# Pacing of the second head's preparation steps inside the first head's units, in the expert stage

A Trainium2 kernel in raw Bass, reviewed for correctness before it was run.

## The reference

~~~python
import numpy as np
import jax
import jax.numpy as jnp
def _softmax(x, axis=-1):
    return jax.nn.softmax(x, axis=axis)
def _gelu(x):
    return jax.nn.gelu(x, approximate=True)
def _silu(x):
    return jax.nn.silu(x)
def _sigmoid(x):
    return jax.nn.sigmoid(x)
def _layernorm(x, axis=-1, eps=1e-05):
    m = jnp.mean(x, axis=axis, keepdims=True)
    v = jnp.var(x, axis=axis, keepdims=True)
    return (x - m) / jnp.sqrt(v + eps)
def _scatter_add(tgt, idx, src, axis=0):
    return tgt.at[idx].add(src)
def _segment_sum(src, seg, n):
    return jax.ops.segment_sum(src, seg, n)
kernel_name = 'mk_decoder_preln_d1_seqx_r2_f2cef7'
def setup_inputs(seed: int=0):
    np.random.seed(seed)
    _w = jnp.asarray
    def _rec_inputs():
        import jax
        import jax.numpy as jnp
        _rk = jax.random.key(seed)
        x = -0.0002928 + 1 * jax.random.normal(jax.random.fold_in(_rk, 1), (8, 224, 512), jnp.float32)
        _lenS = 224 - jax.random.randint(jax.random.fold_in(_rk, 7), (8,), 0, max(1, 224 // 4) + 1, jnp.int32)
        _lenS2 = 750 - jax.random.randint(jax.random.fold_in(_rk, 8), (8,), 0, max(1, 750 // 4) + 1, jnp.int32)
        _ctx_1024P = jax.random.normal(jax.random.fold_in(_rk, 11), (8, 16, 512), jnp.float32)
        _ctx_1024c = jax.random.dirichlet(jax.random.fold_in(_rk, 511), 0.3 * jnp.ones((16,), jnp.float32), (8, 750))
        _ctx_1024t = jnp.einsum('bsk,bkd->bsd', _ctx_1024c, _ctx_1024P)
        _ctx_1024t = _ctx_1024t * jax.lax.rsqrt(jnp.mean(jnp.square(_ctx_1024t)) + 1e-12) * 0.953939
        ctx_1024 = -1.39393e-06 + 0.999914 * (_ctx_1024t + 0.3 * jax.random.normal(jax.random.fold_in(_rk, 611), (8, 750, 512), jnp.float32))
        _validS = jnp.arange(224)[None, :] < _lenS[:, None]
        _validS2 = jnp.arange(750)[None, :] < _lenS2[:, None]
        _causal = jnp.tril(jnp.ones((224, 224), dtype=bool))
        mask_1x1xSxS2_fk0 = jnp.where(jnp.broadcast_to(_validS2[0:1, None, None, :], (1, 1, 224, 750)), 0.0, 1.0).astype(jnp.float32)
        return (x, ctx_1024, mask_1x1xSxS2_fk0)
    x, ctx_1024, mask_1x1xSxS2_fk0 = _rec_inputs()
    def _L0_attn_setup():
        import math
        import jax, jax.numpy as jnp
        import numpy as np
        B, T, C = (2, 1024, 512)
        H, N1, N2, N3 = (16, 6, 4, 6)
        HD = C // H
        def _rotary(T_, hd, dtype):
            inv_freq = 1.0 / 10000.0 ** (jnp.arange(0, hd, 2, dtype=jnp.float32) / hd)
            freqs = jnp.outer(jnp.arange(T_, dtype=jnp.float32), inv_freq)
            return (jnp.cos(freqs)[None, :, None, :].astype(dtype), jnp.sin(freqs)[None, :, None, :].astype(dtype))
        def _apply_rot(x, cos, sin):
            x1, x2 = (x[..., :x.shape[-1] // 2], x[..., x.shape[-1] // 2:])
            return jnp.concatenate([x1 * cos + x2 * sin, -x1 * sin + x2 * cos], axis=-1).astype(x.dtype)
        def _causal_bias(L, S, dtype):
            mask = jnp.triu(jnp.ones((L, S), bool), k=1)
            return jnp.where(mask, jnp.asarray(-jnp.inf, dtype), jnp.asarray(0.0, dtype))
        def _sdpa(q, k, v, scale):
            scores = jnp.einsum('bhtd,bhsd->bhts', q, k) * scale + _causal_bias(q.shape[-2], k.shape[-2], q.dtype)
            return jnp.einsum('bhts,bhsd->bhtd', jax.nn.softmax(scores, axis=-1), v)
        def _hyp_attn(q, k, v, curv):
            eps = 1e-06
            tq = jnp.sqrt(1.0 / curv + jnp.sum(q * q, axis=-1, keepdims=True))
            tk = jnp.sqrt(1.0 / curv + jnp.sum(k * k, axis=-1, keepdims=True))
            inner = jnp.einsum('bhtd,bhsd->bhts', q, k) - tq * jnp.swapaxes(tk, -1, -2)
            arg = jnp.maximum(-curv * inner, 1.0 + 1e-07)
            dis = jnp.sqrt(1.0 / curv) * jnp.arccosh(arg)
            scores = 1.0 / (eps + dis) + _causal_bias(q.shape[-2], k.shape[-2], q.dtype)
            return jnp.einsum('bhts,bhsd->bhtd', jax.nn.softmax(scores, axis=-1), v)
        key = jax.random.key(seed)
        k1, k2, k3 = jax.random.split(key, 3)
        return {'x': jax.random.normal(k1, (B, T, C), jnp.float32), 'qkv_w': jax.random.normal(k2, (3 * C, C), jnp.float32) * C ** (-0.5), 'proj_w': jax.random.normal(k3, (C, C), jnp.float32) * C ** (-0.5), 'proj_b': jnp.zeros((C,), jnp.float32), 'curvature': jnp.ones((1, N2, 1, 1), jnp.float32)}
    _L0_attn_all = _L0_attn_setup()
    _L0_attn_in = {k: v for k, v in _L0_attn_all.items() if k in ('qkv_w', 'proj_w', 'proj_b', 'curvature')}
    del _L0_attn_all
    def _L0_xattn_setup():
        import jax, jax.numpy as jnp
        import numpy as np
        B, T, E, H = (2, 1024, 512, 16)
        key = jax.random.key(seed)
        ks = jax.random.split(key, 8)
        std = 1.0 / np.sqrt(E)
        x = jax.random.normal(ks[0], (B, T, E), dtype=jnp.float32)
        y = jax.random.normal(ks[1], (B, T, E), dtype=jnp.float32)
        mask = jnp.tril(jnp.ones((T, T), dtype=jnp.float32))[None, None]
        Wq = jax.random.normal(ks[2], (E, E), dtype=jnp.float32) * std
        Wk = jax.random.normal(ks[3], (E, E), dtype=jnp.float32) * std
        Wv = jax.random.normal(ks[4], (E, E), dtype=jnp.float32) * std
        Wo = jax.random.normal(ks[5], (E, E), dtype=jnp.float32) * std
        bq = jnp.zeros((E,), jnp.float32)
        bk = jnp.zeros((E,), jnp.float32)
        bv = jnp.zeros((E,), jnp.float32)
        bo = jnp.zeros((E,), jnp.float32)
        return {'x': x, 'y': y, 'mask': mask, 'Wq': Wq, 'bq': bq, 'Wk': Wk, 'bk': bk, 'Wv': Wv, 'bv': bv, 'Wo': Wo, 'bo': bo, 'num_heads': H}
    _L0_xattn_all = _L0_xattn_setup()
    _L0_xattn_in = {k: v for k, v in _L0_xattn_all.items() if k in ('Wq', 'bq', 'Wk', 'bk', 'Wv', 'bv', 'Wo', 'bo')}
    del _L0_xattn_all
    def _L0_ffn_setup():
        import jax, jax.numpy as jnp
        import numpy as np
        H = 8
        KD = 128
        TOPK = 8
        NUM_KEYS = 128
        N_EXPERTS = NUM_KEYS * NUM_KEYS
        N_DIM = 512
        BN_EPS = 1e-05
        def gelu_new(x):
            c = jnp.sqrt(jnp.asarray(2.0 / jnp.pi, x.dtype))
            return 0.5 * x * (1.0 + jnp.tanh(c * (x + 0.044715 * x * x * x)))
        key = jax.random.key(seed)
        ks = jax.random.split(key, 5)
        b, s = (2, 512)
        x = jax.random.normal(ks[0], (b, s, N_DIM), dtype=jnp.float32)
        w_q = jax.random.normal(ks[1], (N_DIM, 2 * H * KD), dtype=jnp.float32) * 0.02
        bn_gamma = jnp.ones((2 * H * KD,), dtype=jnp.float32)
        bn_beta = jnp.zeros((2 * H * KD,), dtype=jnp.float32)
        keys = jax.random.normal(ks[2], (H, NUM_KEYS, 2, KD), dtype=jnp.float32) * 0.02
        down_embed = jax.random.normal(ks[3], (N_EXPERTS, N_DIM), dtype=jnp.float32) * 0.02
        up_embed = jax.random.normal(ks[4], (N_EXPERTS, N_DIM), dtype=jnp.float32) * 0.02
        return {'x': x, 'w_q': w_q, 'bn_gamma': bn_gamma, 'bn_beta': bn_beta, 'keys': keys, 'down_embed': down_embed, 'up_embed': up_embed}
    _L0_ffn_all = _L0_ffn_setup()
    _L0_ffn_in = {k: v for k, v in _L0_ffn_all.items() if k in ('w_q', 'bn_gamma', 'bn_beta', 'keys', 'down_embed', 'up_embed')}
    del _L0_ffn_all
    return {'x': x, 'ctx_1024': ctx_1024, 'mask_1x1xSxS2_fk0': mask_1x1xSxS2_fk0, 'L0_attn_qkv_w': _L0_attn_in['qkv_w'], 'L0_attn_proj_w': _L0_attn_in['proj_w'], 'L0_attn_proj_b': _L0_attn_in['proj_b'], 'L0_attn_curvature': _L0_attn_in['curvature'], 'L0_xattn_Wq': _L0_xattn_in['Wq'], 'L0_xattn_bq': _L0_xattn_in['bq'], 'L0_xattn_Wk': _L0_xattn_in['Wk'], 'L0_xattn_bk': _L0_xattn_in['bk'], 'L0_xattn_Wv': _L0_xattn_in['Wv'], 'L0_xattn_bv': _L0_xattn_in['bv'], 'L0_xattn_Wo': _L0_xattn_in['Wo'], 'L0_xattn_bo': _L0_xattn_in['bo'], 'L0_ffn_w_q': _L0_ffn_in['w_q'], 'L0_ffn_bn_gamma': _L0_ffn_in['bn_gamma'], 'L0_ffn_bn_beta': _L0_ffn_in['bn_beta'], 'L0_ffn_keys': _L0_ffn_in['keys'], 'L0_ffn_down_embed': _L0_ffn_in['down_embed'], 'L0_ffn_up_embed': _L0_ffn_in['up_embed']}
def reference(x, ctx_1024, mask_1x1xSxS2_fk0, L0_attn_qkv_w, L0_attn_proj_w, L0_attn_proj_b, L0_attn_curvature, L0_xattn_Wq, L0_xattn_bq, L0_xattn_Wk, L0_xattn_bk, L0_xattn_Wv, L0_xattn_bv, L0_xattn_Wo, L0_xattn_bo, L0_ffn_w_q, L0_ffn_bn_gamma, L0_ffn_bn_beta, L0_ffn_keys, L0_ffn_down_embed, L0_ffn_up_embed):
    import jax
    import jax.numpy as jnp
    def _L0_attn_ref(x, qkv_w, proj_w, proj_b, curvature):
        import math
        import jax, jax.numpy as jnp
        import numpy as np
        B, T, C = (2, 1024, 512)
        H, N1, N2, N3 = (16, 6, 4, 6)
        HD = C // H
        def _rotary(T_, hd, dtype):
            inv_freq = 1.0 / 10000.0 ** (jnp.arange(0, hd, 2, dtype=jnp.float32) / hd)
            freqs = jnp.outer(jnp.arange(T_, dtype=jnp.float32), inv_freq)
            return (jnp.cos(freqs)[None, :, None, :].astype(dtype), jnp.sin(freqs)[None, :, None, :].astype(dtype))
        def _apply_rot(x, cos, sin):
            x1, x2 = (x[..., :x.shape[-1] // 2], x[..., x.shape[-1] // 2:])
            return jnp.concatenate([x1 * cos + x2 * sin, -x1 * sin + x2 * cos], axis=-1).astype(x.dtype)
        def _causal_bias(L, S, dtype):
            mask = jnp.triu(jnp.ones((L, S), bool), k=1)
            return jnp.where(mask, jnp.asarray(-jnp.inf, dtype), jnp.asarray(0.0, dtype))
        def _sdpa(q, k, v, scale):
            scores = jnp.einsum('bhtd,bhsd->bhts', q, k) * scale + _causal_bias(q.shape[-2], k.shape[-2], q.dtype)
            return jnp.einsum('bhts,bhsd->bhtd', jax.nn.softmax(scores, axis=-1), v)
        def _hyp_attn(q, k, v, curv):
            eps = 1e-06
            tq = jnp.sqrt(1.0 / curv + jnp.sum(q * q, axis=-1, keepdims=True))
            tk = jnp.sqrt(1.0 / curv + jnp.sum(k * k, axis=-1, keepdims=True))
            inner = jnp.einsum('bhtd,bhsd->bhts', q, k) - tq * jnp.swapaxes(tk, -1, -2)
            arg = jnp.maximum(-curv * inner, 1.0 + 1e-07)
            dis = jnp.sqrt(1.0 / curv) * jnp.arccosh(arg)
            scores = 1.0 / (eps + dis) + _causal_bias(q.shape[-2], k.shape[-2], q.dtype)
            return jnp.einsum('bhts,bhsd->bhtd', jax.nn.softmax(scores, axis=-1), v)
        Bx, Tx, Cx = x.shape
        qkv = x @ qkv_w.T
        q, k, v = jnp.split(qkv, 3, axis=-1)
        q = q.reshape(Bx, Tx, H, HD)
        k = k.reshape(Bx, Tx, H, HD)
        v = v.reshape(Bx, Tx, H, HD)
        cos, sin = _rotary(Tx, HD, x.dtype)
        q = _apply_rot(q, cos, sin)
        k = _apply_rot(k, cos, sin)
        q, k, v = (jnp.swapaxes(t, 1, 2) for t in (q, k, v))
        outs = []
        outs.append(_sdpa(q[:, :N1], k[:, :N1], v[:, :N1], 1.0 / math.sqrt(HD)))
        outs.append(_hyp_attn(q[:, N1:N1 + N2], k[:, N1:N1 + N2], v[:, N1:N1 + N2], curvature))
        qn = q[:, N1 + N2:] / jnp.maximum(jnp.linalg.norm(q[:, N1 + N2:], axis=-1, keepdims=True), 1e-12)
        kn = k[:, N1 + N2:] / jnp.maximum(jnp.linalg.norm(k[:, N1 + N2:], axis=-1, keepdims=True), 1e-12)
        outs.append(_sdpa(qn, kn, v[:, N1 + N2:], math.sqrt(HD)))
        y = jnp.concatenate(outs, axis=1)
        y = jnp.swapaxes(y, 1, 2).reshape(Bx, Tx, Cx)
        return y @ proj_w.T + proj_b
    def _L0_xattn_ref(x, y, mask, Wq, bq, Wk, bk, Wv, bv, Wo, bo, num_heads):
        import jax, jax.numpy as jnp
        import numpy as np
        B, T, E, H = (2, 1024, 512, 16)
        Bx, Tq, Emb = x.shape
        Tkv = y.shape[1]
        d = Emb // num_heads
        q = (x @ Wq + bq).reshape(Bx, Tq, num_heads, d)
        k = (y @ Wk + bk).reshape(Bx, Tkv, num_heads, d)
        v = (y @ Wv + bv).reshape(Bx, Tkv, num_heads, d)
        scale = 1.0 / np.sqrt(d).astype(np.float32)
        att = scale * jnp.einsum('bthd,bThd->bhtT', q, k)
        att = att * mask - 10000000000.0 * (1.0 - mask)
        att = jax.nn.softmax(att, axis=-1)
        out = jnp.einsum('bhtT,bThd->bthd', att, v).reshape(Bx, Tq, Emb)
        return out @ Wo + bo
    def _L0_ffn_ref(x, w_q, bn_gamma, bn_beta, keys, down_embed, up_embed):
        import jax, jax.numpy as jnp
        import numpy as np
        H = 8
        KD = 128
        TOPK = 8
        NUM_KEYS = 128
        N_EXPERTS = NUM_KEYS * NUM_KEYS
        N_DIM = 512
        BN_EPS = 1e-05
        def gelu_new(x):
            c = jnp.sqrt(jnp.asarray(2.0 / jnp.pi, x.dtype))
            return 0.5 * x * (1.0 + jnp.tanh(c * (x + 0.044715 * x * x * x)))
        b, n, d = x.shape
        q = jnp.einsum('bnd,de->bne', x, w_q)
        mean = jnp.mean(q, axis=(0, 1))
        var = jnp.var(q, axis=(0, 1))
        q = (q - mean) * jax.lax.rsqrt(var + BN_EPS) * bn_gamma + bn_beta
        q = q.reshape(b, n, 2, H, KD).transpose(2, 0, 1, 3, 4)
        sim = jnp.einsum('pbnhd,hkpd->pbnhk', q, keys)
        sx, ix = jax.lax.top_k(sim[0], TOPK)
        sy, iy = jax.lax.top_k(sim[1], TOPK)
        all_scores = (sx[..., :, None] + sy[..., None, :]).reshape(b, n, H, TOPK * TOPK)
        all_indices = (ix[..., :, None] * NUM_KEYS + iy[..., None, :]).reshape(b, n, H, TOPK * TOPK)
        scores, pk = jax.lax.top_k(all_scores, TOPK)
        indices = jnp.take_along_axis(all_indices, pk, axis=-1)
        wd = down_embed[indices]
        wu = up_embed[indices]
        h = jnp.einsum('bnd,bnhkd->bnhk', x, wd)
        h = gelu_new(h)
        h = jax.nn.softmax(scores, axis=-1) * h
        out = jnp.einsum('bnhk,bnhkd->bnd', h, wu)
        return out
    x = x + _L0_attn_ref(_layernorm(x, axis=-1), L0_attn_qkv_w, L0_attn_proj_w, L0_attn_proj_b, L0_attn_curvature)
    x = x + _L0_xattn_ref(_layernorm(x, axis=-1), ctx_1024, mask_1x1xSxS2_fk0, L0_xattn_Wq, L0_xattn_bq, L0_xattn_Wk, L0_xattn_bk, L0_xattn_Wv, L0_xattn_bv, L0_xattn_Wo, L0_xattn_bo, 16)
    x = x + _L0_ffn_ref(_layernorm(x, axis=-1), L0_ffn_w_q, L0_ffn_bn_gamma, L0_ffn_bn_beta, L0_ffn_keys, L0_ffn_down_embed, L0_ffn_up_embed)
    return x
_drawn_inputs = setup_inputs
def setup_inputs(seed=0):
    import zlib
    import numpy as np
    out = dict(_drawn_inputs(seed))
    spreads = {'L0_attn_proj_b': (0.0, 0.1),
     'L0_attn_curvature': (1.0, 0.6),
     'L0_xattn_bq': (0.0, 0.343),
     'L0_xattn_bk': (0.0, 0.8),
     'L0_xattn_bv': (0.0, 0.1),
     'L0_xattn_bo': (0.0, 0.1),
     'L0_ffn_bn_gamma': (1.0, 0.6),
     'L0_ffn_bn_beta': (0.0, 0.8)}
    factors = {'L0_ffn_w_q': 8.0, 'L0_ffn_keys': 8.0, 'L0_ffn_down_embed': 8.0, 'L0_ffn_up_embed': 8.0}
    for name, (base, spread) in spreads.items():
        noise = np.random.default_rng([zlib.crc32(name.encode()), seed]).standard_normal(out[name].shape)
        drawn = base * np.exp(spread * noise) if base else spread * noise
        out[name] = jnp.asarray(drawn.astype(out[name].dtype))
    for name, factor in factors.items():
        out[name] = (out[name] * factor).astype(out[name].dtype)
    return out
~~~

## The kernel before

This version deadlocked:

~~~text
DeadlockException: Deadlock detected!
simulate(): machine quiescent with 22 timeline(s) still parked — deadlock:
  core 0 I-14746: parked on SemWait { wait: SyncWait { sync_type: semaphore, id: 197, ant_name: Some("e_sims_made"), wait_mode: sem_ge_imm, wait_value: Some(21), wait_reg: None }, receive_overhead_ns: 0 }
  core 0 I-14964: parked on SemWait { wait: SyncWait { sync_type: semaphore, id: 209, ant_name: Some("e_rows_used"), wait_mode: sem_ge_imm, wait_value: Some(8), wait_reg: None }, receive_overhead_ns: 8 }
  core 0 I-18256: parked on DeviceAcquire { device: Engine { engine: PE, component: WAIT_STAGE }, role: OTHER, parts: DeviceParts { mask: 65535, mode: 0 } }
  core 0 I-18256: parked on SemWait { wait: SyncWait { sync_type: semaphore, id: 213, ant_name: Some("e_diag_ready"), wait_mode: sem_ge_imm, wait_value: Some(5), wait_reg: None }, receive_overhead_ns: 29 }
  core 0 I-18258: parked on DeviceAcquire { device: Engine { engine: PE, component: WAIT_STAGE }, role: OTHER, parts: DeviceParts { mask: 65535, mode: 0 } }
  core 0 I-18260: parked on DeviceAcquire { device: Engine { engine: PE, component: WAIT_STAGE }, role: OTHER, parts: DeviceParts { mask: 65535, mode: 0 } }
  core 0 I-18262: parked on DeviceAcquire { device: Engine { engine: PE, component: WAIT_STAGE }, role: OTHER, parts: DeviceParts { mask: 65535, mode: 0 } }
[cut]
~~~

Parts that the change does not touch are left out, as marked.

~~~python
from contextlib import ExitStack
import concourse.bass as bass
from concourse import mybir
F32 = mybir.dt.float32
U32 = mybir.dt.uint32
ALU = mybir.AluOpType
ACT = mybir.ActivationFunctionType
AX_X = mybir.AxisListType.X
B, S, D = 8, 224, 512
SC = 750
H, HD = 16, 32
N_SDPA, N_HYP, N_COS = 6, 4, 6
N_DOT = N_SDPA + N_COS
HEADS = (*range(N_SDPA), *range(N_SDPA + N_HYP, H), *range(N_SDPA, N_SDPA + N_HYP))
P = 128
KC = D // P
TT = 112
NT = S // TT
CT, NC = 125, SC // 125
HC = SC // 2
HB = 3 * TT
NU = NT * H
HYW = TT + S
LN_EPS = 1e-5
NEG = -3.0e38
SQRT_HD = float(HD) ** 0.5
# ... lines 27 to 39 left out
UNITS = self_units()
N_SDOT = NT * N_DOT
SELF_QUADS = [UNITS[u][:1] + (UNITS[u][1] // 4,) for u in range(0, NU, 4)]
NQ = NU // 4
TURNS = [0]
for turn_tile, _ in SELF_QUADS:
    TURNS.append(TURNS[-1] + turn_tile + 1)
QKV_ORDER = (0, 1, 3, 4, 2, 5)
N_NORM = N_COS + N_HYP
NRING, NSELF = 6, 12
ROOT_AT, LN_AT = 0, 4
RECIP_AT = {10: 0, 14: 1, 18: 2, 22: 4, 26: 3, 30: 5}
FRONT_PE = {(0, 1): [("qkv_half", 0)], (0, 3): [("qkv_rest", 0), ("qkv", 1)], (1, 1): [("qkv", 2)], (1, 3): [("qkv", 3)],
# ... lines 53 to 56 left out
FRONT_DVE = {(1, 0): [("rotate", 0)], (1, 3): [("rotate", 1)], (1, 4): [("add_squares", 0)], (2, 0): [("rotate", 2)],
# ... lines 58 to 61 left out
FRONT_ACT = {(2, 0): ("values", 0), (3, 0): ("values", 1), (3, 2): ("keys_out", 0), (4, 0): ("keys_out", 1),
             (4, 2): ("keys_out", 2), (5, 0): ("keys_out", 3), (5, 1): ("turned", 0), (5, 3): ("turned", 2),
             (6, 0): ("keys_out", 4), (6, 1): ("turned", 3), (6, 3): ("turned", 5), (7, 3): ("keys_out", 5)}
def build_attention(nc, a, x2_dram):
    with ExitStack() as ctx:
        def sb(name, shape, dt=F32):
            return ctx.enter_context(nc.sbuf_tensor(name, shape, dt))
        def psum(name, shape):
            return ctx.enter_context(nc.psum_tensor(name, shape, F32))
        def sem(name):
            return ctx.enter_context(nc.semaphore(name))
# ... lines 73 to 263 left out
        def _(pe):
# ... lines 265 to 305 left out
            def turn_qk(b, g):
                t, r = g // 3, g % 3
                pe.wait_ge(qk_scaled.sem, qk_scaled.at(b, 2 * t + min(r, 1) + 1))
                if r == 0:
                    pe.wait_ge(k_ready.sem, k_ready.at(b, 4 + t))
# ... lines 311 to 550 left out
        def _(dve):
# ... lines 552 to 666 left out
            def shift(b, u):
# ... lines 668 to 677 left out
                nc.vector.tensor_tensor_reduce(by_tile(rows_s[:, u % NSELF, 0:nk]), src,
                                               by_tile(causal_of(t)), -1.0, 3.4e38,
                                               ALU.add, ALU.min, neg_max[:, u:u + 1]).then_inc(s_shifted.sem, 1)
            def turned(b, s):
                t, c = SELF_QUADS[s]
# ... lines 683 to 694 left out
            def middle(b, prev):
# ... lines 696 to 718 left out
                for s in range(1, NQ + 1):
                    for u in range(max(4 * s, 8), min(4 * s + 4, NU)):
                        if u in RECIP_AT:
                            i = RECIP_AT[u]
# ... lines 723 to 761 left out
            def shifted(b, u):
# ... lines 763 to 766 left out
                nc.vector.tensor_tensor_reduce(row, row, mask_bias[:, t, :], -1.0, 3.4e38,
                                               ALU.add, ALU.min, neg_max[:, u:u + 1]).then_inc(cs_shifted.sem, 1)
            def front_norm(b):
                dve.wait_ge(rstd_ready.sem, rstd_ready.at(b, 1))
# ... lines 771 to 949 left out
            nc.gpsimd.affine_select(out=ident[:], in_=ident[:], compare_op=ALU.not_equal, fill=1.0, base=0,
                                    pattern=[[-1, P]], channel_multiplier=1).then_inc(pool_consts, 1)
            pool.wait_ge(powers_ready, 1)
            def masks():
                nc.gpsimd.memset(head_rows[:], 0.0)
                nc.gpsimd.memset(causal[:], 0.0).then_inc(pool_consts, 1)
                pool.wait_ge(pool_consts, 3)
                nc.gpsimd.affine_select(out=head_rows[:].rearrange("r k (g d) -> r k g d", d=HD),
                                        in_=head_rows[:].rearrange("r k (g d) -> r k g d", d=HD),
                                        compare_op=ALU.not_equal, fill=1.0, base=0,
                                        pattern=[[-4, NT * KC], [-1, 4], [0, HD]], channel_multiplier=1)
                nc.gpsimd.affine_select(out=causal[:], in_=causal[:], compare_op=ALU.is_ge, fill=NEG, base=TT,
                                        pattern=[[-1, S]], channel_multiplier=1).then_inc(pool_consts, 1)
                pool.wait_ge(consts, 2)
            def root(b, n, cols):
                pool.wait_ge(var_ready.sem, var_ready.at(b, n + 1))
                nc.gpsimd.tensor_tensor(rstd[:, cols], var_eps[:, cols], minus_half[:, cols], ALU.pow)\
                    .then_inc(rstd_ready.sem, 1)
            def with_bias(b):
                pool.wait_ge(x1_ready.sem, x1_ready.at(b, NT))
                nc.gpsimd.tensor_tensor(x_b[:], x1[:], spread(bo[0:TT, :], 1, NT), ALU.add)\
                    .then_inc(x1b_ready.sem, 1)
            def front(b):
                root(b, 0, slice(0, NT))
                for r in range(2 * NT):
                    pool.wait_ge(rot_parts.sem, rot_parts.at(b, r + 1))
                    nc.gpsimd.tensor_tensor(qk[:, r, 0:D], rot_a[:, r % 2, :], rot_b, ALU.add)\
                        .then_inc(rot_ready.sem, 1)
                    pool.wait_ge(rot_ready.sem, rot_ready.at(b, r + 1))
                    heads = qk[:, r, N_SDPA * HD:D]
                    nc.gpsimd.tensor_tensor(squares[:, r % 2, :], heads, heads, ALU.mult).then_inc(sq_ready.sem, 1)
                pool.wait_ge(sums_ready.sem, sums_ready.at(b, 1))
                nc.gpsimd.tensor_tensor(norms[:].rearrange("p r h -> p (r h)"), sums[:].rearrange("p r h -> p (r h)"),
                                        half[:], ALU.pow).then_inc(norms_ready.sem, 1)
            def middle(b, prev):
                pool.wait_ge(arg_ready.sem, arg_ready.at(b, N_HYP * NT))
                pool.sem_inc(passed_pool, 1)
                nc.gpsimd.tensor_scalar(hyp, arg, 1.0, None, ALU.add).then_inc(arg1_ready.sem, 1)
                pool.wait_ge(hyp_root_ready.sem, hyp_root_ready.at(b, 1))
                nc.gpsimd.tensor_tensor(hyp, hyp, arg, ALU.add).then_inc(hyp_sum_ready.sem, 1)
                pool.wait_ge(hyp_ln_ready.sem, hyp_ln_ready.at(b, 1))
                pool.sem_inc(passed_pool, 1)
                for hh in range(N_HYP):
                    part = hyp[:, :, hh * TT:(hh + 1) * TT]
                    last = nc.gpsimd.tensor_scalar(part, part, root_inv_curv[0:TT, hh:hh + 1], 1e-6, ALU.mult, ALU.add)
                last.then_inc(hyp_scaled.sem, 1)
                if prev is not None:
                    pool.wait_ge(x2_ready.sem, x2_ready.at(prev, NT))
                nc.gpsimd.tensor_tensor(x_b[:], x_in[:], spread(proj_b[0:TT, :], 1, NT), ALU.add)\
                    .then_inc(xb_ready.sem, 1)
                for t in range(NT):
                    root(b, 1 + t, slice(t, t + 1))
            front(0)
            masks()
            middle(0, None)
            for b in range(B - 1):
                front(b + 1)
                with_bias(b)
                middle(b + 1, b)
            with_bias(last)
HF = 8
KD = 128
NK = 128
TOP = 8
NF = 2 * HF
TOK = B * S
NTF = TOK // P
QC = 4
QN = TOK // QC
TPB = 2
NG = -(-NTF // TPB)
RING = 6
HU = TOP // 2
SPT = TOP // HU
NV = NTF * SPT
ND = TOP // HU
BN_EPS = 1e-5
PICK = NTF * TOP
FIRST_TILES = 2
PIECES = ((0, FIRST_TILES), (FIRST_TILES, NTF))
def build_experts(nc, a, out, x2_dram, acc, xn_all, xn_t, ident):
    with ExitStack() as ctx:
        def sb(name, shape, dt=F32):
            return ctx.enter_context(nc.sbuf_tensor("e_" + name, shape, dt))
        def psum(name, shape):
            return ctx.enter_context(nc.psum_tensor("e_" + name, shape, F32))
        def sem(name):
            return ctx.enter_context(nc.semaphore("e_" + name))
        rows = sb("rows", [P, RING, HU, 2 * D])
        w_q = sb("w_q", [P, 2, KC, KD])
        keys = sb("keys", [P, 2, NK])
        gamma = sb("gamma", [P, NF])
        beta = sb("beta", [P, NF])
        stats = sb("stats", [P, QC, 6])
        mean_var = sb("mean_var", [P, 2])
        var_eps = sb("var_eps", [P, 1])
        std = sb("std", [P, 1])
        rstd = sb("rstd", [P, 1])
        scale = sb("scale", [P, 1])
        shift = sb("shift", [P, 1])
        q_t = sb("q_t", [P, TOK])
        best = sb("best", [P, 2, NTF, TOP])
        best_at = sb("best_at", [P, 2, NTF, TOP], U32)
        best_at_f = sb("best_at_f", [P, 2, NTF, TOP])
        row_stats = sb("row_stats", [P, 2, 6])
        row_mean = sb("row_mean", [P, NTF, 2])
        row_var = sb("row_var", [P, NTF])
        row_rstd = sb("row_rstd", [P, NTF])
        row_bias = sb("row_bias", [P, NTF])
        minus_half = sb("minus_half", [P, 2])
        top = sb("top", [P, NTF, TOP])
        at = sb("at", [P, NTF, TOP], U32)
        at_xy = sb("at_xy", [P, 2, PICK], U32)
        at_f = sb("at_f", [P, 2, PICK])
        chosen = sb("chosen", [P, 2, PICK])
        eight = sb("eight", [P, TOP])
        soft = sb("soft", [P, NTF, TOP])
        soft_sum = sb("soft_sum", [P, NTF])
        idx_next = sb("idx_next", [P, PICK], U32)
        gate_next = sb("gate_next", [P, PICK])
        idx = sb("idx", [P, PICK], U32)
        gate = sb("gate", [P, PICK])
        hidden = sb("hidden", [P, 2, HU])
        active = sb("active", [P, 2, HU])
        weight = sb("weight", [P, 2, HU])
        diag = sb("diag", [P, TOP, P])
        ps_q = [psum(f"ps_q{i}", [P, 512]) for i in range(QC)]
        ps_m = [psum(f"ps_m{i}", [P, 512]) for i in range(2)]
        ps_out = [psum(f"ps_out{i}", [P, 512]) for i in range(2)]
        x2_in = [sem(f"x2_in{g}") for g in range(NTF // 2)]
        ident_made = sem("ident_made")
        row_var_ready = sem("row_var_ready")
        row_rstd_made = sem("row_rstd_made")
        row_bias_made = sem("row_bias_made")
        row_rstd_ready = sem("row_rstd_ready")
        xn_even = sem("xn_even")
        xn_odd = sem("xn_odd")
        xn_turned = sem("xn_turned")
        xn_t_ready = sem("xn_t_ready")
        small_in = sem("small_in")
        iota_ready = sem("iota_ready")
        w_loaded = [sem(f"w_loaded{s}") for s in range(2)]
        q_done = sem("q_done")
        bn_var = sem("bn_var")
        bn_std = sem("bn_std")
        affine_ready = sem("affine_ready")
        q_ready = sem("q_ready")
        sims_made = sem("sims_made")
        searched = sem("searched")
        soft_in = sem("soft_in")
        soft_out = sem("soft_out")
        idx_ready = sem("idx_ready")
        idx_here = sem("idx_here")
        rows_in = [sem(f"rows_in{g}") for g in range(RING)]
        rows_used = sem("rows_used")
        hidden_ready = sem("hidden_ready")
        active_ready = sem("active_ready")
        weight_ready = sem("weight_ready")
        diag_ready = sem("diag_ready")
        acc_done = sem("acc_done")
        out_stored = sem("out_stored")
        passed_dve = sem("passed_dve")
        passed_pool = sem("passed_pool")
        def nth(head, half):
            return 2 * head + half
        def uses(slot):
            return (NV - 1 - slot) // RING + 1
        def q_bank(head, half, c):
            if head == 0 and half == 1:
                return (ps_out[0], ps_out[1], ps_q[0], ps_q[1])[c]
            return ps_q[c]
        def piece_of(n0, n1):
            n = n1 - n0
            pair = q_t[:, 0:n * TOP * TOP].rearrange("p (t x y) -> p t x y", x=TOP, y=TOP)
            match = q_t[:, 0:2 * n * TOP * TOP].rearrange("p (s t k j) -> p s t k j", s=2, k=TOP, j=TOP)
            return pair, match
        def chunk_tiles(c):
            return -(-QN * (c + 1) // P)
        def group(g):
            return range(g * TPB, min(NTF, (g + 1) * TPB))
        PE_STEPS = {k: [] for k in range(40)}
        DVE_STEPS = {k: [] for k in range(40)}
        for half, (p0, m0) in enumerate(((0, 12), (12, 23))):
            for i in range(2 * QC):
                PE_STEPS[p0 + i].append(("project", half, i))
            for c in range(QC):
                DVE_STEPS[p0 + 2 * c + 3].append(("count", half, c))
            DVE_STEPS[p0 + 10].append(("affine", half, 0))
            for g in range(NG):
                PE_STEPS[m0 + g].append(("match", half, g))
                DVE_STEPS[m0 + g + 2].append(("search", half, g))
        for k, part in ((32, 0), (33, 1), (34, 2), (35, 3)):
            DVE_STEPS[k].append(("pairs", 0, part))
        for k, part in ((36, 0), (36, 1), (37, 2), (38, 3), (39, 4)):
            DVE_STEPS[k].append(("choice", 0, part))
        ACT_STEPS = {9: [("root", 0, 0)], 10: [("affine", 0, 0)], 21: [("root", 1, 0)], 22: [("affine", 1, 0)],
                     35: [("soften", 0, 0)]}
        N_STEPS = 40
        LEAD = 20
        AHEAD = 2 * QC
        FIRST_TURNS = [0, *(min(N_STEPS, AHEAD + 3 * v // 2) for v in range(1, NV + 1))]
        SECOND_TURNS = [0, 1, 2, 3, 4, 5, 6, 7, 8, 10, 12, 13, 14, 15, 16, 17, 18, 19, 20]
        SECOND_AT = NV - len(SECOND_TURNS) + 1
        def steps_in(h, v):
            if h == 0:
                found = [(1, k) for k in range(FIRST_TURNS[v], FIRST_TURNS[v + 1])]
                if v >= SECOND_AT:
                    found += [(2, k) for k in range(SECOND_TURNS[v - SECOND_AT], SECOND_TURNS[v - SECOND_AT + 1])]
                return found
            found = []
            if h + 1 < HF and v + LEAD < N_STEPS:
                found.append((h + 1, v + LEAD))
            if h + 2 < HF and v >= NV - LEAD:
                found.append((h + 2, v - NV + LEAD))
            return found
        def two_before(h, t):
            return (h, t - 2) if t >= 2 else (h - 1, NTF - 2 + t)
        def run_heads(steps, unit, finish):
            for h in range(HF):
                for v in range(NV):
                    def step():
                        for head, k in steps_in(h, v):
                            steps(head, k)
                    unit(h, v // SPT, v % SPT, step)
            finish()
        block = ctx.enter_context(nc.Block())
        @block.sync
        def _(sp):
            x2_v = x2_dram.rearrange("(n p) d -> p n d", p=P)
            def x2_group(g):
                n = slice(2 * g, 2 * g + 2)
                sp.dma_start(acc[:, n, :], x2_v[:, n, :]).then_inc(x2_in[g], 16)
            w_v = a["ffn_wq"].rearrange("(c p) (f n) -> f p c n", p=P, n=KD)
            k_v = a["keys_t"].rearrange("p (f n) -> f p n", n=NK)
            def block_in(head, half):
                f = head + half * HF
                src = w_v[bass.ds(f, 1)].rearrange("o p c n -> (o p) c n")
                sp.dma_start(w_q[:, half], src).then_inc(w_loaded[half], 16)
                src = k_v[bass.ds(f, 1)].rearrange("o p n -> (o p) n")
                sp.dma_start(keys[:, half], src).then_inc(w_loaded[half], 16)
            for g in range(3):
                x2_group(g)
            block_in(0, 0)
            for g in range(3, NTF // 2):
                x2_group(g)
            sp.dma_start(gamma[:], a["gamma"]).then_inc(small_in, 16)
            sp.dma_start(beta[:], a["beta"]).then_inc(small_in, 16)
            block_in(0, 1)
            for h in range(HF - 1):
                for half in range(2):
                    sp.wait_ge(sims_made, NG * nth(h, half) + NG)
                    block_in(h + 1, half)
            for t in range(NTF):
                sp.wait_ge(acc_done, NTF * (HF - 1) + t + 1 + 2)
                sp.dma_start(out.rearrange("b s d -> (b s) d")[t * P:(t + 1) * P, :], acc[:, t, :])\
                    .then_inc(out_stored, 16)
            sp.wait_ge(out_stored, 16 * NTF)
        @block.gpsimd
        def _(pool):
            nc.gpsimd.memset(ident[:], 0.0)
            nc.gpsimd.memset(minus_half[:], -0.5).then_inc(ident_made, 1)
            pool.wait_ge(ident_made, 1)
            nc.gpsimd.affine_select(out=ident[:], in_=ident[:], compare_op=ALU.not_equal, fill=1.0, base=0,
                                    pattern=[[-1, P]], channel_multiplier=1).then_inc(ident_made, 1)
            nc.gpsimd.iota(eight[:], [[1, TOP]], channel_multiplier=0, allow_small_or_imprecise_dtypes=True)\
                .then_inc(iota_ready, 1)
            for g in range(NTF // 2):
                n = slice(2 * g, 2 * g + 2)
                pool.wait_ge(row_var_ready, g + 1)
                nc.gpsimd.tensor_tensor(row_rstd[:, n], row_var[:, n], minus_half[:], ALU.pow)\
                    .then_inc(row_rstd_made, 1)
                pool.wait_ge(row_rstd_made, g + 1)
                nc.gpsimd.tensor_tensor(row_bias[:, n], row_mean[:, n, 0], row_rstd[:, n], ALU.mult)\
                    .then_inc(row_bias_made, 1)
                pool.wait_ge(row_bias_made, g + 1)
                nc.gpsimd.tensor_scalar(row_bias[:, n], row_bias[:, n], -1.0, None, ALU.mult)\
                    .then_inc(row_rstd_ready, 1)
            table = a["experts"]
            for h in range(HF):
                for v in range(NV):
                    if h == 0 and v in (0, SPT * FIRST_TILES):
                        pool.wait_ge(idx_ready, 1 if v == 0 else 2)
                        pool.sem_inc(passed_pool, 1)
                    if h >= 1 and v == 0:
                        pool.wait_ge(idx_ready, h + 2)
                        pool.sem_inc(passed_pool, 1)
                    if h >= 1 and v % (NV // 2) == 0:
                        part = slice(v // (NV // 2) * PICK // 2, (v // (NV // 2) + 1) * PICK // 2)
                        nc.gpsimd.tensor_copy(idx[:, part], idx_next[:, part]).then_inc(idx_here, 1)
                        pool.wait_ge(idx_here, 2 * (h - 1) + v // (NV // 2) + 1)
                    last = v - RING if v >= RING else v + (NV - 1 - v) // RING * RING - NV
                    pool.wait_ge(rows_used, NV * h + last + 1 + RING)
                    pool.sem_inc(passed_pool, 1)
                    for k in range(HU):
                        e = v * HU + k
                        pool.indirect_dma_start(rows[:, v % RING, k, :], None, table[:, :],
                                                bass.IndirectOffsetOnAxis(ap=idx[:, e:e + 1], axis=0))\
                            .then_inc(rows_in[v % RING], 16)
        @block.tensor
        def _(pe):
            def project(head, half, i):
                n, c, part = nth(head, half), i // 2, i % 2
                if i == 0:
                    pe.wait_ge(w_loaded[half], 32 * head + 32)
                if part == 0:
                    if n == 0:
                        pe.wait_ge(xn_t_ready, chunk_tiles(c))
                    elif n == 1 and c < 2:
                        pe.wait_ge(xn_t_ready, NTF)
                    elif n == 1:
                        pe.wait_ge(q_ready, c - 1)
                    elif n == 2:
                        pe.wait_ge(q_ready, 2 * QC)
                    else:
                        pe.wait_ge(q_ready, QC * (n - 1) + c + 1)
                for kc in (2 * part, 2 * part + 1):
                    mm = nc.tensor.matmul(q_bank(head, half, c)[:, 0:QN], w_q[:, half, kc, :], xn_t[:, kc, c * QN:(c + 1) * QN],
                                          start=(kc == 0), stop=(kc == KC - 1))
                if part == 1:
                    mm.then_inc(q_done, 1)
            def match_keys(head, half, g):
                n = nth(head, half)
                pe.wait_ge(q_ready, QC * n + -(-P * TPB * (g + 1) // QN))
                if n >= 1 or g >= 2:
                    pe.wait_ge(searched, NG * n + g - 1)
                for i in group(g):
                    mm = nc.tensor.matmul(ps_m[g % 2][:, (i % TPB) * NK:(i % TPB + 1) * NK],
                                          q_t[:, i * P:(i + 1) * P], keys[:, half, :], start=True, stop=True)
                mm.then_inc(sims_made, 1)
            def steps(head, k):
                for stage, half, part in PE_STEPS.get(k, ()):
                    if head == 1 and k < AHEAD:
                        continue
                    (project if stage == "project" else match_keys)(head, half, part)
            def unit(h, t, s, step):
                v = SPT * t + s
                step()
                if s == 0:
                    pe.wait_ge(acc_done, NTF * h + t + 1)
                for k in range(HU):
                    pe.wait_ge(diag_ready, HU * (NV * h + v) + k + 1)
                    mm = nc.tensor.matmul(ps_out[t % 2][:], diag[:, HU * (v % ND) + k, :], rows[:, v % RING, k, D:],
                                          start=(s == 0 and k == 0), stop=(s == SPT - 1 and k == HU - 1))
                mm.then_inc(rows_used, 1)
            def turn(n):
                if n % 2 == 0:
                    pe.wait_ge(xn_even, n // 2 + 1)
                else:
                    pe.wait_ge(xn_odd, n // 2 + 1)
                if n >= 2:
                    pe.wait_ge(xn_t_ready, n - 1)
                for c in range(KC):
                    mm = nc.tensor.transpose(ps_out[n % 2][:, c * P:(c + 1) * P], xn_all[:, n, c * P:(c + 1) * P],
                                             ident[:])
                mm.then_inc(xn_turned, 1)
            def first_head():
                pe.wait_ge(ident_made, 2)
                done = 0
                for c in range(QC):
                    for n in range(done, chunk_tiles(c)):
                        turn(n)
                    done = chunk_tiles(c)
                    for part in range(2):
                        project(0, 0, 2 * c + part)
                group_at = {1: (0, 1), 2: (2, 3), 3: (4, 5, 6)}
                for c in range(QC):
                    for part in range(2):
                        project(0, 1, 2 * c + part)
                    for g in group_at.get(c, ()):
                        match_keys(0, 0, g)
                ahead_at = {2: (0, 1, 2, 3, 4), 4: (5,), 5: (6,), 6: (7,)}
                for g in range(NG):
                    match_keys(0, 1, g)
                    for i in ahead_at.get(g, ()):
                        project(1, 0, i)
            pe.sem_inc(rows_used, RING)
            first_head()
            run_heads(steps, unit, lambda: None)
        @block.vector
        def _(dve):
            def count(head, half, c):
                dve.wait_ge(q_done, QC * nth(head, half) + c + 1)
                nc.vector.bn_stats(stats[:, c, :], q_bank(head, half, c)[:, 0:QN])
                if c == QC - 1:
                    nc.vector.drain()
                    nc.vector.bn_aggr(mean_var[:], stats[:].rearrange("p c n -> p (c n)"))
                    nc.vector.drain()
                    nc.vector.tensor_scalar(var_eps[:], mean_var[:, 1:2], BN_EPS, None, ALU.add).then_inc(bn_var, 1)
            def affine(head, half):
                f = head + half * HF
                dve.wait_ge(bn_std, nth(head, half) + 1)
                nc.vector.reciprocal(rstd[:], std[:])
                nc.vector.drain()
                nc.vector.tensor_tensor(scale[:], rstd[:], gamma[:, bass.ds(f, 1)], ALU.mult)
                nc.vector.drain()
                nc.vector.tensor_tensor(shift[:], mean_var[:, 0:1], scale[:], ALU.mult)
                nc.vector.drain()
                nc.vector.tensor_tensor(shift[:], beta[:, bass.ds(f, 1)], shift[:], ALU.subtract)\
                    .then_inc(affine_ready, 1)
            def search(head, half, g):
                dve.wait_ge(sims_made, NG * nth(head, half) + g + 1)
# ... lines 1351 to 1422 left out
            def add_rows(h, t):
                if h < 0:
                    return
                dve.wait_ge(rows_used, NV * h + SPT * (t + 1) + RING)
                nc.vector.tensor_tensor(acc[:, t, :], acc[:, t, :], ps_out[t % 2][:], ALU.add).then_inc(acc_done, 1)
            def unit(h, t, s, step):
# ... lines 1429 to 1442 left out
                step()
                dve.wait_ge(active_ready, NV * h + v + 1)
                nc.vector.tensor_tensor(weight[:, b, :], active[:, b, :], gate[:, HU * v:HU * (v + 1)], ALU.mult)\
                    .then_inc(weight_ready, 1)
# ... lines 1447 to 1497 left out
        def _(act):
# ... lines 1499 to 1520 left out
            def unit(h, t, s, step):
                v = SPT * t + s
                b = v % 2
                act.wait_ge(hidden_ready, NV * h + v + 1)
                nc.scalar.activation(active[:, b, :], hidden[:, b, :], ACT.Gelu_apprx_tanh).then_inc(active_ready, 1)
                act.wait_ge(weight_ready, NV * h + v + 1)
                act.wait_ge(rows_used, NV * h + v - ND + 1 + RING)
                for k in range(HU):
                    nc.scalar.activation(diag[:, HU * (v % ND) + k, :], ident[:], ACT.Copy, scale=weight[:, b, k:k + 1])\
# ... lines 1530 to 1552 left out
def build(nc, a, out):
    x2_dram = nc.dram_tensor("x2_dram", [TOK, D], F32, kind="Internal").ap()
    build_attention(nc, a, x2_dram)
    with ExitStack() as ctx:
        def sb(name, shape):
            return ctx.enter_context(nc.sbuf_tensor(name, shape, F32))
# ... lines 1559 to 1563 left out
def kernel(**inputs):
# ... lines 1565 to 1595 left out
    aps = {k: nc.dram_tensor("in_" + k, v.shape, mb.dt.from_np(v.dtype), kind="ExternalInput").ap() for k, v in arrays.items()}
    out = nc.dram_tensor("out_0", (B, S, D), mb.dt.float32, kind="ExternalOutput").ap()
# ... lines 1598 to 1600 left out
~~~

## The change

While head 0 consumes its gathered expert rows, TensorE (from step 8 on), VectorE and ScalarE also run their parts of the 40 preparation steps of head 1, a few per unit, from one shared table. The change redraws the table so that unit 0 takes steps 0 to 9 and later units alternate between one step and two. ScalarE's root then falls in an earlier unit than the VectorE affine that needs its result, for both halves, which removes the cycle that stopped the previous version. The total stays at 40 steps, finished by unit 20.

~~~diff
--- before.py
+++ after.py
@@ -1146,9 +1146,9 @@
                      35: [("soften", 0, 0)]}
         N_STEPS = 40
         LEAD = 20
         AHEAD = 2 * QC
-        FIRST_TURNS = [0, *(min(N_STEPS, AHEAD + 3 * v // 2) for v in range(1, NV + 1))]
+        FIRST_TURNS = [0, *(min(N_STEPS, AHEAD + 2 + 3 * v // 2) for v in range(NV))]
         SECOND_TURNS = [0, 1, 2, 3, 4, 5, 6, 7, 8, 10, 12, 13, 14, 15, 16, 17, 18, 19, 20]
         SECOND_AT = NV - len(SECOND_TURNS) + 1
         def steps_in(h, v):
             if h == 0:
~~~

## The check

The check is the build for the chip, then a run in the instruction-level simulator with its race detector on. The run must end, and the outputs must be finite and agree with the reference within bounds. The ways it can end:

A. it passes
B. a data race: two accesses to the same memory (SBUF, PSUM or DRAM) that nothing orders, a PSUM bank conflict among them
C. a semaphore race: a wait that different increments can meet, or an increment or clear that is not ordered with a wait and can change what the wait sees
D. deadlock or hang: instructions wait on each other for ever, whether the build finds the cycle, the simulator stops, or the run times out
E. NaN or inf turns up in an output or on the way
F. wrong values: finite, but they differ from the reference by more than the check allows
G. a read of memory that was never written or still holds another tile's data, or an access out of bounds
H. the build refuses the kernel: no space, an operand or instruction that the hardware rules do not allow, or a check of the builder such as low-precision accumulation
I. the chip stops the program with an error

## The review, before the run

**Constants.** TOK is 1792, so NTF = 14, SPT = 2, NV = 28, NG = 7 and AHEAD = 8. The new table is 0, 10, 11, 13, 14, 16, 17, 19, 20, 22, 23, 25, 26, 28, 29, 31, 32, 34, 35, 37, 38, 40, then 40 to the end. It has 29 entries, so `FIRST_TURNS[v + 1]` is in range. No step is lost or doubled.

**The old cycle.** The old table put steps 9 and 10 together in unit 1.
- VectorE's `affine` at step 10 waits `bn_std`, which ScalarE's root at step 9 raises.
- VectorE runs `step()` before it makes `weight`. The parked `e_diag_ready >= 5` means the diagonal for unit 1 never came. That fits ScalarE running its steps after its own `weight_ready` wait.
- The rule is therefore that a VectorE step needing a ScalarE step must lie in a later unit.

**The rule under the new table.**
- Half 0: root 9 is in unit 0 and affine 10 in unit 1. Safe.
- Half 1: root 21 is in unit 8 (steps 20, 21) and affine 22 in unit 9. Safe. The old table had 21 and 22 together.
- Head 2: `SECOND_TURNS` puts 8 and 9 in unit 18, and 10 and 11 in unit 19. Safe.
- Softmax: `soften` is step 35 and `choice` parts 0 and 1 are step 36. Unit 18 now holds both; the old table separated them. If part 0 or 1 waits `soft_out`, the cycle returns at unit 18. If the wait sits with the gate in parts 2 to 4 (units 19 and 20), it is safe. The body is not shown. Parts 0 and 1 probably split `at` into `at_xy` and `at_f`, and need no exponentials.

**VectorE in unit 0.** `count(1,0,3)` waits `q_done` 12. PE issues `project(1, 0, 7)` in `first_head`, before unit 0, so the count is met.

**PE waits.**
- `match_keys(1,0,0)`, step 12, is in unit 2. It needs `q_ready` 9 from ScalarE's affine in unit 1. No cycle.
- A match of group g and the search of group g-2 share a step. PE waits for VectorE in the same unit, while that search needs only a match from two steps earlier. Safe.
- Half 1 matches start in unit 10, after ScalarE's affine in unit 9.
- `project(2,0,0)` in unit 10 waits `q_ready` 13, met in unit 9. Its weights wait `sims_made` 21, reached at step 18 in unit 6.

**Semaphore order.** Head 1's projections end in unit 7 and head 2's begin in unit 10. Head 1's matches end in unit 14 and head 2's begin in unit 20. The cumulative counts stay in order.

**PSUM.** For `ps_m`, group 6 of one half and group 0 of the next use the same bank, and the `searched` wait is one short. The next half's `q_ready` depends on an affine that VectorE runs after that last search, so the order holds. For `ps_q`, each reprojection waits the `q_ready` of its reader.

**q_t reuse.** ScalarE's affine for head 2 (step 10) runs in unit 19. Head 1's `choice` parts 3 and 4 run in unit 20. If part 3 still reads the match area in `q_t` and ScalarE has no further wait, that is a race. The old table had the same placement of step 38, so the change does not create it, though the earlier run never got that far.

**Small buffers.** `scale` and `shift` are rewritten only after the older reader: VectorE's next affine waits a root that follows ScalarE's previous affine. Shapes and arithmetic do not change, so numerics should hold.

**Least trusted place.** Steps 35 and 36 sharing unit 18, then `q_t` in units 19 and 20. The gate is the natural consumer of the exponentials and belongs late, so passing is more likely.

Chances: A 0.60, B 0.10, C 0.02, D 0.22, E 0.01, F 0.03, G 0.01, H 0.005, I 0.005.

Forecast: A

## The result

The version failed with a data race.

~~~text
RaceCondition: Single-core race (core 0)
READ(e_q_t) without proper synchronization with prior op WRITE(e_q_t) which is Activation instruction #1468, but this READ is only synchronized with Activation instructions through #1463.
Prior Instruction I-24538 : ACT Activation wait:S[e_sims_made]>=28 out=[dt.float32@e_q_t_set:[[1792, 128], [1, 448]]] in=[dt.float32@e_ps_q0_set:[[512, 128], [1, 448]], dt.float32@e_shift_set:[[1, 128], [1, 1]], dt.float32@e_scale_set:[[1, 128], [1, 1]], 0] func=ActivationFunctionType.Identity  update:S[e_q_ready]++1
Current Instruction I-21483 : DVE TensorReduce out=[dt.float32@e_chosen_set:[[224, 128], [1, 112]]] in=[dt.float32@e_q_t_set:[[1792, 128], [8, 112], [1, 8]]] op=AluOpType.add axis=AxisListType.X 
~~~

## The repair

A later version passed the same check. Against the failing version:

~~~diff
--- before.py
+++ after.py
@@ -1142,19 +1142,19 @@
             DVE_STEPS[k].append(("pairs", 0, part))
         for k, part in ((36, 0), (36, 1), (37, 2), (38, 3), (39, 4)):
             DVE_STEPS[k].append(("choice", 0, part))
         ACT_STEPS = {9: [("root", 0, 0)], 10: [("affine", 0, 0)], 21: [("root", 1, 0)], 22: [("affine", 1, 0)],
                      35: [("soften", 0, 0)]}
         N_STEPS = 40
         LEAD = 20
         AHEAD = 2 * QC
         FIRST_TURNS = [0, *(min(N_STEPS, AHEAD + 2 + 3 * v // 2) for v in range(NV))]
-        SECOND_TURNS = [0, 1, 2, 3, 4, 5, 6, 7, 8, 10, 12, 13, 14, 15, 16, 17, 18, 19, 20]
+        SECOND_TURNS = [0, 1, 2, 3, 4, 5, 6, 7, 8, 10, 12, 13, 14, 15, 16, 17, 18, 20]
         SECOND_AT = NV - len(SECOND_TURNS) + 1
         def steps_in(h, v):
             if h == 0:
                 found = [(1, k) for k in range(FIRST_TURNS[v], FIRST_TURNS[v + 1])]
                 if v >= SECOND_AT:
                     found += [(2, k) for k in range(SECOND_TURNS[v - SECOND_AT], SECOND_TURNS[v - SECOND_AT + 1])]
                 return found
             found = []
             if h + 1 < HF and v + LEAD < N_STEPS:
~~~

## Why

**Where the two accesses sit.** The prior WRITE takes `e_ps_q0` into 448 columns of `q_t` after waiting `sims_made` at 28. That count is 4·NG, so it is the affine for n = 4: head 2, half 0. By `q_bank`, `ps_q0` makes it chunk 0, columns 0 to 447. It is ScalarE's step 10 for head 2.

The READ sums groups of eight over 896 columns of `q_t` into `chosen`. That is one half of the `match` view in `piece_of`, which for 14 tiles covers all 1792 columns of `q_t`. It belongs to head 1's `choice`.

**The turns.**
- `SECOND_TURNS` has 19 entries, so `SECOND_AT` is 10. Unit 18 takes head 2's steps 8 and 9, and unit 19 takes 10 and 11.
- The new `FIRST_TURNS` gives unit 18 head 1's steps 35 and 36, unit 19 step 37, and unit 20 steps 38 and 39.
- So ScalarE may overwrite `q_t` in unit 19, while VectorE runs `choice` parts 3 and 4 only in unit 20.

**Why nothing orders them.** VectorE's last shown wait on ScalarE before unit 20's `step()` is `dve.wait_ge(active_ready, NV * h + v + 1)` in unit 19. That covers unit 19's Gelu. ScalarE then issues four diagonal copies, and the affine comes next: 1 + 4 + 1 instructions. If the Gelu is #1463, the affine is #1468, exactly the two numbers in the message. This also places ScalarE's steps after its diagonal copies.

In the other direction, unit 19's `weight_ready` puts VectorE's work up to that unit before the affine. It does not cover unit 20. The `sims_made` wait covers PE's last match on the old queries, not VectorE's later use of `q_t` as scratch. The message gives the write as the prior operation, so in the simulator the read came after it.

**Which part reads.** For heads from 1 on, `steps_in` puts step 38 and the next head's step 10 both in unit 18, and step 39 in unit 19. The repaired version passed with that left alone. An unordered read of `q_t` in part 4 would race there, so the failing read is in part 3, step 38.

**Origin.** The `FIRST_TURNS` edit did not create the fault. The old table also had step 38 in unit 20 and step 10 in unit 19, but that version deadlocked before reaching them. The edit did remove the deadlock: this run got to unit 20, and the repaired version passed with the same `FIRST_TURNS`.

**The repair.** Dropping 19 from `SECOND_TURNS` leaves 18 entries. `SECOND_AT = NV - len(SECOND_TURNS) + 1` becomes 11, so every head 2 step before 19 starts one unit later.
- Steps 8 and 9 fall in unit 19, and steps 10 and 11 in unit 20. Root and affine stay in separate units.
- In unit 20 `steps_in` lists head 1's 38 and 39 before head 2's 10, so VectorE reads first.
- VectorE then issues its own affine and the weights. ScalarE's affine follows `act.wait_ge(weight_ready, NV * h + v + 1)` for unit 20.
- Unit 27 takes steps 18 and 19, so no step is lost.

This is a cure, because existing semaphores now put the read before the write. It rests on the tables, however. The change adds no wait that ties ScalarE's write to VectorE's last read of `q_t`, so another redraw could reopen the gap.

**Not settled.** The bodies of `choice` and of ScalarE's affine are left out. The message names only chunk 0, and whether later chunks also collide is not shown.

## On a chip

Yes, it can do harm: when ScalarE's affine lands first, head 1's `chosen` is summed in part from head 2's queries, and the expert picks made from it can come out wrong. What a wrong index would do further on is not shown. This rests on the printed code and on the Trainium skill's "Trainium Architecture — The Big Picture", which says that engines run in parallel and are ordered only through semaphores.

## The review in hindsight

The review named the cause and chose another letter. It wrote "If part 3 still reads the match area in `q_t` and ScalarE has no further wait, that is a race", with the right units, and then gave B 0.10 and forecast A.

The remark "The old table had the same placement of step 38, so the change does not create it" is true, but it says nothing about whether the race is there, and the forecast left the race at 0.10. The old version deadlocked earlier, as the review itself said, so that placement had never been tested. Age was no evidence of safety. The closing argument, "The gate is the natural consumer of the exponentials and belongs late, so passing is more likely", answers only the suspicion about steps 35 and 36 and leaves `q_t` open.

The body of `choice` is left out, but two printed places pointed to the race. `piece_of` lays the match area over all of `q_t` for 14 tiles. `steps_in` for later heads puts step 38 and the next head's step 10 in the same unit, reader listed first. Head 0's tables put the writer one unit ahead of that pattern.

The deadlock analysis was right: in head 0's units every root now precedes its affine by a unit, and the run went past those units.

## What to carry to other kernels

When a change removes a deadlock, trace the code after the stopping point as if it were new, because the run that deadlocked did not test it. Where hand-written tables interleave two iterations over one buffer, list for each unit the last reader of the old contents and the first writer of the new, scratch uses included, and compare with the regular schedule of later iterations. A wait that counts one engine's reads does not by itself cover another engine's later reads of the same bytes.
